# A change to a kernel

A Trainium2 kernel in raw Bass. Each change is traced through the code before it is run; then its result is given, and at the end why.

## The inputs

From the reference program:

~~~python
kernel_name = 'mk_recurrent_d1_jaxref_r8_f9bd36'
~~~

The reference program's inputs, by name, type and shape:

~~~text
L0_attn_x: float32 [1, 2048, 128]
L0_attn_w_qkv: float32 [3072, 128]
L0_attn_w_fproj: float32 [64, 32]
L0_attn_b_fproj: float32 [64]
L0_attn_w_out: float32 [128, 1024]
L0_attn_b_out: float32 [128]
L0_ffn_router_w: float32 [128, 64]
L0_ffn_router_b: float32 [64]
L0_ffn_w1: float32 [64, 128, 32]
L0_ffn_b1: float32 [64, 32]
L0_ffn_w2: float32 [64, 32, 128]
L0_ffn_b2: float32 [64, 128]
L0_ffn_sw1: float32 [2, 128, 256]
L0_ffn_sb1: float32 [2, 256]
L0_ffn_sw2: float32 [2, 256, 128]
L0_ffn_sb2: float32 [2, 128]
~~~

## The kernel

This version passes the check below. Parts that the changes do not touch are left out, as marked.

~~~python
from contextlib import ExitStack
import numpy as np
import concourse.bass as bass
from concourse import mybir
F32 = mybir.dt.float32
F32R = mybir.dt.float32r
F16 = mybir.dt.float16
U32 = mybir.dt.uint32
ALU = mybir.AluOpType
ACT = mybir.ActivationFunctionType
AX = mybir.AxisListType
RMAX = bass.bass_isa.ReduceOp.absmax
P = 128
N = 2048
D = 128
NT = N // P
H = 16
DH = 64
PAIRS = H // 2
QC = 512
NQ = N // QC
QT = QC // P
STEPS = N // (2 * P)
UNITS = 2 * NQ
PAIR_STEPS = UNITS * STEPS
PF = 4
KC = N // 512
LEAD = 3
WCOLS = 5 * DH
E = 64
TOPK = 8
HID = 2560
NB = HID // P
NBR = 2048 // P
EPS = 1e-5
SCALE = DH ** -0.5
VW = 2 * DH + 2
OW = 2 * DH + 1
DMA = 16
MOVES = 18
MAX_AT = 2
PROJ_AT = (0, 3, 7, 9)
ROT_AT = (1, 5, 8, 11)
V_AT = (15, 23)
SPLIT_AT = 24
def dve_low(L):
    return 512 if 2 <= L % (NQ * STEPS) < 17 else 384
# ... lines 48 to 69 left out
PRE = head_items() + max_items(0) + [("turn_max", 0)] + max_items(1)[:2 * (STEPS - MAX_AT)]
A1 = len(PRE) + sum(len(items(0, s, False)) for s in range(STEPS))
AP = sum(len(items(U, s, False)) for U in range(1, UNITS + 1) for s in range(STEPS))
def program(nc, x, w_head, wqkv_all, wf, bf, four, cos, sin, w_out, b_out, rw, rb, w1, b1, w2, b2, sb2,
            expand, eye, out):
    ctx = ExitStack()
    with ctx:
        def sb(name, shape, dt, where=ctx):
            return where.enter_context(nc.sbuf_tensor(name, shape, dt))
        def sem(name):
            return ctx.enter_context(nc.semaphore(name))
        gate = sb("gate", [P, NT, D], F32)
        xh16 = sb("xh16", [P, N], F16)
        xl16 = sb("xl16", [P, N], F16)
        cos_sb = sb("cos_sb", [P, N], F32)
        sin_sb = sb("sin_sb", [P, N], F32)
        fenc = sb("fenc", [P, N], F32)
        eye_sb = sb("eye_sb", [P, P], F32)
        bout_sb = sb("bout_sb", [P, D], F32)
        wmax = sb("wmax", [P, 4], F32)
        early = ExitStack()
        x_sb = sb("x_sb", [P, NT, D], F32, early)
        xn = sb("xn", [P, NT, D], F32, early)
        x_hi = sb("x_hi", [P, N], F32R, early)
        x_lo = sb("x_lo", [P, N], F32R, early)
        stats = sb("stats", [P, NT, 6], F32, early)
        mv = sb("mv", [P, NT, 2], F32, early)
        rs = sb("rs", [P, 4, NT], F32, early)
        wqkv_sb = sb("wqkv_sb", [P, 3 * H * DH], F32, early)
        four_sb = sb("four_sb", [32, N], F32, early)
        wf_sb = sb("wf_sb", [32, P], F32, early)
        bf_sb = sb("bf_sb", [P, 1], F32, early)
        rw_sb = sb("rw_sb", [P, E], F32, early)
        rw_hi = sb("rw_hi", [P, E], F32R, early)
        rw_lo = sb("rw_lo", [P, E], F32R, early)
        rb_sb = sb("rb_sb", [P, E], F32, early)
        logit = sb("logit", [P, NT, E], F32, early)
# ... lines 107 to 110 left out
        cwt = sb("cwt", [P, NT, 2, E], F32, early)
        cw = sb("cw", [P, N], F32R, early)
        ex_in = sb("ex_in", [P, NBR, P], F32, early)
        ex = sb("ex", [P, NBR, P], F32R, early)
        w1_sb = sb("w1_sb", [P, HID], F32, early)
        w1_hi = sb("w1_hi", [P, HID], F32R, early)
        w1_lo = sb("w1_lo", [P, HID], F32R, early)
        b1_sb = sb("b1_sb", [P, NB], F32, early)
        w2_sb = sb("w2_sb", [P, NB, D], F32, early)
        b2_sb = sb("b2_sb", [P, D], F32, early)
        b2_hi = sb("b2_hi", [P, D], F32R, early)
        b2_lo = sb("b2_lo", [P, D], F32R, early)
        sb2_sb = sb("sb2_sb", [P, 2], F32, early)
        sb2_sum = sb("sb2_sum", [P, 1], F32, early)
        act_h = sb("act_h", [P, 2, 512], F32, early)
        hid = sb("hid", [P, 2, 512], F32, early)
        gate_t = sb("gate_t", [P, 512], F32, early)
        early.close()
# ... lines 129 to 153 left out
        ps_s = ctx.enter_context(nc.psum_tensor("ps_s", [P, 2, 2, 512], F32))
        ps_a = ctx.enter_context(nc.psum_tensor("ps_a", [P, 2, 512], F32))
        ps_o = ctx.enter_context(nc.psum_tensor("ps_o", [P, 2, 512], F32))
        ld_again = sem("ld_again")
        ld_x, ld_mlp, ld_pos = sem("ld_x"), sem("ld_mlp"), sem("ld_pos")
        dve_seq = sem("dve_seq")
        var_ready, std_ready = sem("var_ready"), sem("std_ready")
        xn_ready, xt_ready, x_split = sem("xn_ready"), sem("xt_ready"), sem("x_split")
        fenc_ready = sem("fenc_ready")
        wmax_ready, wvall_ready = sem("wmax_ready"), sem("wvall_ready")
        logit_ready, shifted, exps = sem("logit_ready"), sem("shifted"), sem("exps")
        cw_tok, cw_turned, cw_ready = sem("cw_tok"), sem("cw_turned"), sem("cw_ready")
        h_ready, c_ready, sil_ready = sem("h_ready"), sem("c_ready"), sem("sil_ready")
        hid_ready, y_done = sem("hid_ready"), sem("y_done")
        gate_sil, gate_turned, gate_done = sem("gate_sil"), sem("gate_turned"), sem("gate_done")
        w_loaded, w_high, w_split = sem("w_loaded"), sem("w_high"), sem("w_split")
# ... lines 170 to 179 left out
        MLP_LOADS = 13
# ... lines 181 to 184 left out
        def _(sp):
            sp.dma_start(x_sb[:], x[0].rearrange("(t p) d -> p t d", p=P)).then_inc(ld_x, DMA)
            sp.dma_start(eye_sb[:], eye).then_inc(ld_x, DMA)
            for dst, src in ((rw_sb, rw), (rb_sb, rb), (wf_sb, wf), (bf_sb, bf), (four_sb, four),
                             (wqkv_sb, wqkv_all), (w1_sb, w1), (b1_sb, b1), (ex_in, expand), (w2_sb, w2),
                             (b2_sb, b2), (sb2_sb, sb2), (bout_sb, b_out)):
                sp.dma_start(dst[:], src).then_inc(ld_mlp, DMA)
            sp.dma_start(cos_sb[:], cos).then_inc(ld_pos, DMA)
            sp.dma_start(sin_sb[:], sin).then_inc(ld_pos, DMA)
            sp.wait_ge(gate_done, 4)
            sp.dma_start(w_in[:], w_head[0]).then_inc(w_loaded, DMA)
            def move(first, end, a, chunks):
                sp.wait_ge(lo_done, chunks + end)
                c = slice(first * 512, end * 512)
                for dst, src, p0 in ((qm1[a][0:DH, c], qk_hi, 0), (qm1[a][DH:P, c], qk_lo, 0),
                                     (km1[a][0:DH, c], qk_hi, DH), (km1[a][DH:P, c], qk_hi, DH),
                                     (qm2[a][0:DH, c], qk_hi, 0), (km2[a][0:DH, c], qk_lo, DH)):
                    sp.dma_start(dst.bitcast(F32), src[p0:p0 + DH, c].bitcast(F32)).then_inc(moved, DMA)
            def max_row(U, consumed):
                a, qc = (U // NQ) % 2, U % NQ
                sp.wait_ge(aux_free, consumed)
                for part in range(2):
                    sp.dma_start(qm2[a][DH + part:DH + part + 1, qc * QC:(qc + 1) * QC].bitcast(F32)
# ... lines 208 to 244 left out
            sp.wait_ge(pl_dve, PAIRS * PAIR_STEPS)
            sp.wait_ge(pl_pool, PAIRS * PAIR_STEPS)
            sp.dma_start(x_again, x[0].rearrange("(t p) d -> p t d", p=P)).then_inc(ld_again, DMA)
            for c in range(NQ):
                sp.wait_ge(fin, c + 1)
                sp.dma_start(out_v[:, QT * c:QT * c + QT, :], o_sb[:, QT * c:QT * c + QT, :]).then_inc(stored, DMA)
            sp.wait_ge(stored, NQ * DMA)
        @block.tensor
        def _(pe):
            mm = nc.tensor.matmul
            def mm3(dst, s_hi, s_lo, m_hi, m_lo, start=True, stop=True):
                mm(dst, s_hi, m_hi, start=start, stop=False)
                mm(dst, s_lo, m_hi, start=False, stop=False)
                return mm(dst, s_hi, m_lo, start=False, stop=stop)
            pe.wait_ge(ld_x, 2 * DMA)
            for c in range(4):
                pe.wait_ge(xn_ready, c + 1)
                for i in range(4):
                    last = nc.tensor.transpose(ps_s[:, c // 2, c % 2, i * P:(i + 1) * P], xn[:, 4 * c + i, :], eye_sb[:])
                last.then_inc(xt_ready, 1)
            pe.wait_ge(x_split, 4)
            pe.wait_ge(ld_mlp, MLP_LOADS * DMA)
            for c in range(4):
                mm(ps_s[:, c // 2, c % 2, :], wf_sb[:], four_sb[:, c * 512:(c + 1) * 512], start=True, stop=True)\
                    .then_inc(fenc_ready, 1)
            pe.wait_ge(dve_seq, 1)
            for i in range(NT):
                dst = ps_o[:, i // 8, (i % 8) * E:(i % 8 + 1) * E]
# ... lines 273 to 276 left out
            pe.wait_ge(cw_tok, 1)
            for c in range(4):
                if c >= 2:
                    pe.wait_ge(cw_ready, c - 1)
                for i in range(4):
                    last = nc.tensor.transpose(ps_a[:, c % 2, i * P:(i + 1) * P], cwt[:, 4 * c + i, :, :], eye_sb[:])
                last.then_inc(cw_turned, 1)
            pe.wait_ge(cw_ready, 4)
            with pe.Fori(0, 4) as tc:
                tok = bass.ts(tc, 512)
                def down(j):
                    if j < NBR:
                        pe.wait_ge(hid_ready, tc * NBR + (j + 1))
                    else:
                        pe.wait_ge(sil_ready, tc * NB + (j + 1))
                    mm(ps_o[:, 0, :], w2_sb[:, j, :], hid[:, j % 2, :], start=False, stop=(j == NB - 1))\
                        .then_inc(y_done, 1)
                mm(ps_o[:, 0, :], b2_hi[:], cw[:, tok], start=True, stop=False)
                mm(ps_o[:, 0, :], b2_lo[:], cw[:, tok], start=False, stop=False)
                for j in range(NB):
                    if j >= 2:
                        pe.wait_ge(sil_ready, tc * NB + (j - 1))
                    c = slice(j * P, (j + 1) * P)
                    mm3(ps_s[:, j % 2, 0, :], w1_hi[:, c], w1_lo[:, c], x_hi[:, tok], x_lo[:, tok]).then_inc(h_ready, 1)
                    if j < NBR:
                        mm(ps_s[:, j % 2, 1, :], ex[:, j, :], cw[:, tok], start=True, stop=True).then_inc(c_ready, 1)
                    if j >= 1:
                        down(j - 1)
                down(NB - 1)
                pe.wait_ge(gate_sil, tc + 1)
                for i in range(4):
                    last = nc.tensor.transpose(ps_a[:, 0, i * P:(i + 1) * P], gate_t[:, i * P:(i + 1) * P], eye_sb[:])
                last.then_inc(gate_turned, 1)
            pe.wait_ge(gate_done, 4)
            def aux(it, k, g, hn, wo_count, turned):
                kind, bank = it[0], k % 2
                dst = ps_a[:, bank, :]
                if k >= 2:
                    pe.wait_ge(aux_free, k - 1 + AP * g)
                if kind == "max":
                    _, U, qt, kc = it
                    a, qc = (U // NQ) % 2, U % NQ
                    if qc == 0 and qt == 0 and kc == 0:
                        pe.wait_ge(moved, DMA * MOVES * (U // NQ + 1) + 2 * DMA * MOVES * g)
                    q0 = qc * QC + qt * P
                    last = mm(dst, qm1[a][:, q0:q0 + P], km1[a][:, kc * 512:(kc + 1) * 512], start=True, stop=True)
                elif kind == "turn_max":
                    U = it[1]
                    pe.wait_ge(max_ready, U + 1 + UNITS * g)
                    last = mm(ps_a[0:QT, bank, 0:P], max_n[:, U % 2, :], eye_sb[:], start=True, stop=True)
                elif kind in ("proj", "rot"):
                    if it == ("proj", 0):
                        pe.wait_ge(w_split, hn + 1)
                    w = slice(0, P) if kind == "proj" else slice(P, 2 * P)
                    t = slice(it[1] * 512, (it[1] + 1) * 512)
                    last = mm3(dst, w_hi[:, w], w_lo[:, w], xh16[:, t], xl16[:, t])
                elif kind == "v":
                    for i in range(8):
                        t = slice((8 * it[1] + i) * P, (8 * it[1] + i + 1) * P)
                        last = mm3(dst[:, i * DH:(i + 1) * DH], xh16[:, t], xl16[:, t], w_hi[:, 2 * P:], w_lo[:, 2 * P:])
                elif kind == "turn_o":
                    pe.wait_ge(o_ready, NQ + it[1] + 1 + UNITS * g)
                    for i in range(QT):
                        last = nc.tensor.transpose(dst[:, i * P:(i + 1) * P], o_sb[:, QT * it[1] + i, :], eye_sb[:])
                else:
                    pe.wait_ge(aux_free, turned + AP * g)
                    pe.wait_ge(wo_loaded, wo_count)
                    for i in range(QT):
                        last = mm(dst[:, i * P:(i + 1) * P], ot_sb[:, i * P:(i + 1) * P], wo_sb[:], start=True, stop=True)
                last.then_inc(aux_ready, 1)
            def scores(L, i, g):
                U = L // STEPS
# ... lines 349 to 361 left out
            def times_v(L, n, g):
                U = L // STEPS
# ... lines 364 to 385 left out
            def unit(U, g, k, last):
                turned = 0
                for s in range(STEPS):
                    L = U * STEPS + s
# ... lines 390 to 421 left out
        def _(act):
            act.wait_ge(var_ready, 1)
            nc.scalar.activation(rs[:, 1, :], rs[:, 0, :], ACT.Sqrt).then_inc(std_ready, 1)
            act.wait_ge(shifted, 1)
            nc.scalar.activation(prob[:], logit[:], ACT.Exp).then_inc(exps, 1)
            act.wait_ge(cw_ready, 4)
            with act.Fori(0, 4) as tc:
                for j in range(NB):
                    act.wait_ge(h_ready, tc * NB + (j + 1))
                    if j < NBR:
                        if j >= 2:
                            act.wait_ge(hid_ready, tc * NBR + (j - 1))
                        dst = act_h[:, j % 2, :]
                    else:
                        act.wait_ge(y_done, tc * NB + (j - 1))
                        dst = hid[:, j % 2, :]
                    nc.scalar.activation(dst, ps_s[:, j % 2, 0, :], ACT.Silu, bias=b1_sb[:, j:j + 1]).then_inc(sil_ready, 1)
                act.wait_ge(y_done, tc * NB + NB)
                nc.scalar.activation(gate_t[:], ps_o[:, 0, :], ACT.Silu, bias=sb2_sum[:, 0:1]).then_inc(gate_sil, 1)
            act.wait_ge(gate_done, 4)
            def exp_step(L, g):
                act.wait_ge(s_ready, L + 1 + PAIR_STEPS * g)
                if L >= PF:
                    act.wait_ge(pl_dve, L - PF + 1 + PAIR_STEPS * g)
                    act.wait_ge(pl_pool, L - PF + 1 + PAIR_STEPS * g)
                if L >= 4:
                    act.wait_ge(pv_done, L - 3 + PAIR_STEPS * g)
                nc.scalar.activation(pf[:, L % PF, :].rearrange("p (i q) -> p i q", i=2), ps_s[:, L % 2, :, :],
                                     ACT.Exp, scale=SCALE)
                nc.scalar.activation(ph[:, L % 4, :].rearrange("p (i q) -> p i q", i=2), ps_s[:, L % 2, :, :],
                                     ACT.Exp, scale=SCALE).then_inc(probs_ready, 1)
            def high_part(c, hn, first):
                if c == 0 and not first:
                    act.wait_ge(moved, DMA * MOVES * hn)
# ... lines 456 to 462 left out
            def unit(U, g, last):
                for s in range(STEPS):
                    L = U * STEPS + s
# ... lines 466 to 484 left out
        def _(dve):
            V = nc.vector
            seq = [0]
            def link(ins):
                seq[0] += 1
                ins.then_inc(dve_seq, 1)
                dve.wait_ge(dve_seq, seq[0])
            dve.wait_ge(ld_mlp, MLP_LOADS * DMA)
            V.tensor_copy(rw_hi[:], rw_sb[:]).then_inc(w_high, 1)
            dve.wait_ge(w_high, 1)
            link(V.tensor_tensor(rw_lo[:], rw_sb[:], rw_hi[:].bitcast(F32), ALU.subtract))
            dve.wait_ge(ld_x, 2 * DMA)
            for i in range(NT):
                st = V.bn_stats(stats[:, i, :], x_sb[:, i, :])
# ... lines 499 to 501 left out
            link(st)
            V.tensor_scalar(rs[:, 0, :], mv[:, :, 1], EPS, None, ALU.add).then_inc(var_ready, 1)
            dve.wait_ge(std_ready, 1)
            link(V.reciprocal(rs[:, 2, :], rs[:, 1, :]))
# ... lines 506 to 509 left out
            for i in range(NT):
                ins = V.tensor_scalar(xn[:, i, :], x_sb[:, i, :], mv[:, i, 0:1], rs[:, 1, i:i + 1], ALU.subtract, ALU.mult)
                if i % 4 == 3:
                    ins.then_inc(xn_ready, 1)
            for c in range(4):
                dve.wait_ge(xt_ready, c + 1)
                t = slice(c * 512, (c + 1) * 512)
                link(V.tensor_copy(x_hi[:, t], ps_s[:, c // 2, c % 2, :]))
                V.tensor_tensor(x_lo[:, t], ps_s[:, c // 2, c % 2, :], x_hi[:, t].bitcast(F32), ALU.subtract)
                link(V.tensor_copy(xh16[:, t], ps_s[:, c // 2, c % 2, :]))
                V.tensor_tensor(xl16[:, t], ps_s[:, c // 2, c % 2, :], xh16[:, t], ALU.subtract).then_inc(x_split, 1)
            link(V.tensor_copy(w1_hi[:], w1_sb[:]))
            V.tensor_tensor(w1_lo[:], w1_sb[:], w1_hi[:].bitcast(F32), ALU.subtract)
            V.tensor_copy(ex[:], ex_in[:])
            link(V.tensor_copy(b2_hi[:], b2_sb[:]))
            V.tensor_tensor(b2_lo[:], b2_sb[:], b2_hi[:].bitcast(F32), ALU.subtract)
            V.tensor_tensor(sb2_sum[:], sb2_sb[:, 0:1], sb2_sb[:, 1:2], ALU.add)
            for c in range(4):
                dve.wait_ge(fenc_ready, c + 1)
                V.tensor_scalar(fenc[:, c * 512:(c + 1) * 512], ps_s[:, c // 2, c % 2, :], bf_sb[:, 0:1], None, ALU.add)
            V.tensor_reduce(wmax[:, 0:1], wqkv_sb[:], AX.X, ALU.max, apply_absolute_value=True).then_inc(wmax_ready, 1)
            dve.wait_ge(logit_ready, 1)
            for b in range(2):
                ins = V.tensor_tensor(logit[:, 8 * b:8 * b + 8, :], ps_o[:, b, :].rearrange("p (t e) -> p t e", t=8),
# ... lines 534 to 551 left out
            for i in range(2):
                ins = V.tensor_tensor(cwt[:, :, i, :], logit[:], rstat[:, 4, :].unsqueeze(2).to_broadcast([P, NT, E]), ALU.mult)
            ins.then_inc(cw_tok, 1)
            for c in range(4):
                dve.wait_ge(cw_turned, c + 1)
                t = slice(c * 512, (c + 1) * 512)
                link(V.tensor_copy(cw[:, t], ps_a[:, c % 2, :]))
                V.tensor_tensor(cw[E:, t], ps_a[E:, c % 2, :], cw[E:, t].bitcast(F32), ALU.subtract).then_inc(cw_ready, 1)
            with dve.Fori(0, 4) as tc:
                for j in range(NBR):
                    dve.wait_ge(sil_ready, tc * NB + (j + 1))
                    dve.wait_ge(c_ready, tc * NBR + (j + 1))
                    if j >= 2:
                        dve.wait_ge(y_done, tc * NB + (j - 1))
                    V.tensor_tensor(hid[:, j % 2, :], ps_s[:, j % 2, 1, :], act_h[:, j % 2, :], ALU.mult)\
                        .then_inc(hid_ready, 1)
                dve.wait_ge(gate_turned, tc + 1)
                V.tensor_copy(gate[:, bass.ts(tc, 4), :], ps_a[:, 0, :].rearrange("p (t d) -> p t d", t=4))\
                    .then_inc(gate_done, 1)
            dve.wait_ge(gate_done, 4)
            dve.wait_ge(ld_pos, 2 * DMA)
            dve.wait_ge(wvall_ready, 1)
# ... lines 574 to 577 left out
            def split_weights(hn):
                dve.wait_ge(w_loaded, DMA * (hn + 1))
                V.tensor_scalar(w_hi[:], w_in[:], wmax[:, 3:4], None, ALU.mult).then_inc(w_high, 1)
                dve.wait_ge(w_high, hn + 2)
                V.scalar_tensor_tensor(out=w_lo[:], in0=w_in[:], scalar=wmax[:, 3:4], in1=w_hi[:],
                                       op0=ALU.mult, op1=ALU.subtract).then_inc(w_split, 1)
            def combine_max(U, g, k):
                dve.wait_ge(aux_free, k)
                V.tensor_reduce(max_n[:, U % 2, :], max_p[:, U % 2, :, :], AX.X, ALU.max, negate=True).then_inc(max_ready, 1)
            def low_probs(L, g):
                dve.wait_ge(probs_ready, L + 1 + PAIR_STEPS * g)
                c = slice(0, dve_low(L))
                V.tensor_tensor(pl[:, L % 4, c], pf[:, L % PF, c], ph[:, L % 4, c], ALU.subtract).then_inc(pl_dve, 1)
            def aux(it, k, g, hn, first, vpar):
                kind = it[0]
# ... lines 593 to 597 left out
                elif kind == "turn_max":
                    U = it[1]
# ... lines 600 to 631 left out
            def unit(U, g, k, last):
                hd = U // NQ
                hn = hd + 1 + 2 * g
                for s in range(STEPS):
                    L = U * STEPS + s
# ... lines 637 to 671 left out
            for it in (("turn_o", NQ - 1), ("out_proj", NQ - 1)):
                aux(it, k, PAIRS - 1, 0, False, 0)
                k += 1
            dve.wait_ge(ld_again, DMA)
            dve.wait_ge(aux_free, k + AP * (PAIRS - 1))
            for c in range(NQ):
# ... lines 678 to 681 left out
                link(V.tensor_tensor(s_acc[:, t, :], s_acc[:, t, :], gate[:, t, :], ALU.mult))
                V.tensor_tensor(o_sb[:, t, :], s_acc[:, t, :], x_again[:, t, :], ALU.add).then_inc(fin, 1)
        @block.gpsimd
        def _(pool):
            G = nc.gpsimd
            pool.wait_ge(wmax_ready, 1)
            G.partition_all_reduce(wmax[:, 1:2], wmax[:, 0:1], P, RMAX).then_inc(wvall_ready, 1)
            pool.wait_ge(wvall_ready, 1)
            pool.wait_ge(gate_done, 4)
            for a in range(2):
                G.memset(km2[a][DH:DH + 2, :].bitcast(F32), 1.0).then_inc(const_ready, 1)
                pool.wait_ge(const_ready, 2 * a + 1)
                G.memset(v_sb[a][:, :, DH:DH + 1], 1.0).then_inc(const_ready, 1)
                pool.wait_ge(const_ready, 2 * a + 2)
            def rope_add(c, hn, k):
                pool.wait_ge(aux_free, k)
                G.tensor_tensor(turn2[:, c % 2, :], turn2[:, c % 2, :], fenc[:, c * 512:(c + 1) * 512], ALU.add).then_inc(rope_a, 1)
                pool.wait_ge(rope_a, 4 * hn + c + 1)
                G.tensor_tensor(turn1[:, c % 2, :], turn1[:, c % 2, :], turn2[:, c % 2, :], ALU.add).then_inc(rope_sum, 1)
            def low_part(c, hn):
                pool.wait_ge(hi_done, 4 * hn + c + 1)
                G.tensor_tensor(qk_lo[:, c * 512:(c + 1) * 512], turn1[:, c % 2, :],
                                qk_hi[:, c * 512:(c + 1) * 512].bitcast(F32), ALU.subtract).then_inc(lo_done, 1)
# ... lines 705 to 718 left out
            def unit(U, g, k, last):
# ... lines 720 to 723 left out
                for s in range(STEPS):
                    L = U * STEPS + s
# ... lines 726 to 759 left out
def constants():
    freqs = (10000.0 ** (-np.arange(0, DH, 2, dtype=np.float64) / DH)).astype(np.float32)
    pos = np.arange(N, dtype=np.float32)[:, None]
    ang = (pos * freqs).astype(np.float64)
    cos = np.repeat(np.cos(ang), 2, axis=1).T.astype(np.float32)
    sin = np.repeat(np.sin(ang), 2, axis=1).T.astype(np.float32)
    sin[:DH // 2] *= -1
    ff = (pos * np.arange(1, 17, dtype=np.float32)).astype(np.float64)
    four = np.concatenate([np.sin(ff), np.cos(ff)], axis=1).T.astype(np.float32)
    expand = np.zeros((P, NBR, P), np.float32)
    for j in range(NBR):
        for c in range(P):
            expand[4 * j + c // 32, j, c] = expand[E + 4 * j + c // 32, j, c] = 1
    return {"cos": np.concatenate([cos, cos]), "sin": np.concatenate([sin, sin]), "four": four,
            "expand": expand, "eye": np.eye(P, dtype=np.float32)}
def kernel(**inputs):
# ... lines 776 to 783 left out
    w1 = _np.concatenate([i["ffn_w1"].transpose(1, 0, 2).reshape(D, -1), i["ffn_sw1"].transpose(1, 0, 2).reshape(D, -1)], axis=1)
    b1 = _np.concatenate([i["ffn_b1"].reshape(-1), i["ffn_sb1"].reshape(-1)]).reshape(NB, P).T
    w2 = _np.concatenate([i["ffn_w2"].reshape(-1, D), i["ffn_sw2"].reshape(-1, D)]).reshape(NB, P, D).transpose(1, 0, 2)
    wf = i["attn_w_fproj"].T
    bf = i["attn_b_fproj"][:, None]
    c = constants()
    arrays = {
# ... lines 791 to 793 left out
        "b_out": _np.tile(i["attn_b_out"], (P, 1)), "rw": i["ffn_router_w"],
        "rb": _np.tile(i["ffn_router_b"], (P, 1)), "w1": w1, "b1": b1, "w2": w2,
# ... lines 796 to 799 left out
    args = [nc.dram_tensor(k, v.shape, _mybir.dt.from_np(v.dtype), kind="ExternalInput").ap() for k, v in arrays.items()]
    args.append(nc.dram_tensor("out", (1, N, D), _mybir.dt.float32, kind="ExternalOutput").ap())
# ... lines 802 to 805 left out
~~~

## The check

Each version is built for the chip and then run in the instruction-level simulator with its race detector on. The run must end, and the outputs must be finite and agree with the reference within bounds. A version can fail by a data race, a semaphore race, a deadlock, NaN or inf, wrong values, a read of memory that it has not written, or a refusal by the build. The simulator fills memory that was never written with NaN and refuses most reads of bytes that still belong to an earlier tile.

## Change 1, to the kernel above

~~~diff
--- before.py
+++ after.py
@@ -32,6 +32,9 @@
 HID = 2560
 NB = HID // P
 NBR = 2048 // P
+NBS = NB - NBR
+SHARED = NQ * NBS
+DOWN = 3
 EPS = 1e-5
 SCALE = DH ** -0.5
 VW = 2 * DH + 2
@@ -88,15 +91,11 @@
         bout_sb = sb("bout_sb", [P, D], F32)
         wmax = sb("wmax", [P, 4], F32)
         early = ExitStack()
-        x_sb = sb("x_sb", [P, NT, D], F32, early)
-        xn = sb("xn", [P, NT, D], F32, early)
         x_hi = sb("x_hi", [P, N], F32R, early)
         x_lo = sb("x_lo", [P, N], F32R, early)
         stats = sb("stats", [P, NT, 6], F32, early)
         mv = sb("mv", [P, NT, 2], F32, early)
         rs = sb("rs", [P, 4, NT], F32, early)
-        wqkv_sb = sb("wqkv_sb", [P, 3 * H * DH], F32, early)
-        four_sb = sb("four_sb", [32, N], F32, early)
         wf_sb = sb("wf_sb", [32, P], F32, early)
         bf_sb = sb("bf_sb", [P, 1], F32, early)
         rw_sb = sb("rw_sb", [P, E], F32, early)
@@ -108,23 +107,32 @@
         rest = sb("rest", [P, NT, E], F32, early)
         top = sb("top", [P, NT, TOPK], F32, early)
         rstat = sb("rstat", [P, 5, NT], F32, early)
-        cwt = sb("cwt", [P, NT, 2, E], F32, early)
         cw = sb("cw", [P, N], F32R, early)
-        ex_in = sb("ex_in", [P, NBR, P], F32, early)
         ex = sb("ex", [P, NBR, P], F32R, early)
-        w1_sb = sb("w1_sb", [P, HID], F32, early)
         w1_hi = sb("w1_hi", [P, HID], F32R, early)
         w1_lo = sb("w1_lo", [P, HID], F32R, early)
         b1_sb = sb("b1_sb", [P, NB], F32, early)
-        w2_sb = sb("w2_sb", [P, NB, D], F32, early)
+        w2_hi = sb("w2_hi", [P, HID], F32R, early)
+        w2_lo = sb("w2_lo", [P, HID], F32R, early)
         b2_sb = sb("b2_sb", [P, D], F32, early)
         b2_hi = sb("b2_hi", [P, D], F32R, early)
         b2_lo = sb("b2_lo", [P, D], F32R, early)
         sb2_sb = sb("sb2_sb", [P, 2], F32, early)
         sb2_sum = sb("sb2_sum", [P, 1], F32, early)
-        act_h = sb("act_h", [P, 2, 512], F32, early)
-        hid = sb("hid", [P, 2, 512], F32, early)
+        with ExitStack() as over:
+            ex_in = sb("ex_in", [P, NBR, P], F32, over)
+        hid = sb("hid", [P, 4, 512], F32, early)
         gate_t = sb("gate_t", [P, 512], F32, early)
+        with ExitStack() as over:
+            four_sb = sb("four_sb", [32, N], F32, over)
+        cwt = sb("cwt", [P, NT, 2, E], F32, early)
+        with ExitStack() as over:
+            xn = sb("xn", [P, NT, D], F32, over)
+            w1_sb = sb("w1_sb", [P, HID], F32, over)
+            w2_sb = sb("w2_sb", [P, HID], F32, over)
+        hid_hi = sb("hid_hi", [P, 4, 512], F32R, early)
+        hid_lo = sb("hid_lo", [P, 4, 512], F32R, early)
+        wqkv_sb = sb("wqkv_sb", [P, 3 * H * DH], F32, early)
         early.close()
         qm1 = [sb(f"qm1_{a}", [P, N], F32R) for a in range(2)]
         km1 = [sb(f"km1_{a}", [P, N], F32R) for a in range(2)]
@@ -152,19 +160,28 @@
         ot_sb = sb("ot_sb", [P, QC], F32)
         s_acc = sb("s_acc", [P, NT, D], F32)
         ps_s = ctx.enter_context(nc.psum_tensor("ps_s", [P, 2, 2, 512], F32))
+        with ExitStack() as over:
+            ps_y = over.enter_context(nc.psum_tensor("ps_y", [P, N], F32))
         ps_a = ctx.enter_context(nc.psum_tensor("ps_a", [P, 2, 512], F32))
         ps_o = ctx.enter_context(nc.psum_tensor("ps_o", [P, 2, 512], F32))
         ld_again = sem("ld_again")
-        ld_x, ld_mlp, ld_pos = sem("ld_x"), sem("ld_mlp"), sem("ld_pos")
+        ld_x = [sem(f"ld_x{c}") for c in range(4)]
+        ld_eye, ld_small, ld_w1, ld_w2, ld_ex = sem("ld_eye"), sem("ld_small"), sem("ld_w1"), sem("ld_w2"), sem("ld_ex")
+        ld_pos, ld_wqkv = sem("ld_pos"), sem("ld_wqkv")
         dve_seq = sem("dve_seq")
         var_ready, std_ready = sem("var_ready"), sem("std_ready")
-        xn_ready, xt_ready, x_split = sem("xn_ready"), sem("xt_ready"), sem("x_split")
-        fenc_ready = sem("fenc_ready")
+        xn_ready, xt_ready = sem("xn_ready"), sem("xt_ready")
+        x_high, x_split = sem("x_high"), sem("x_split")
+        rw_high, rw_split, b2_high, b2_split = sem("rw_high"), sem("rw_split"), sem("b2_high"), sem("b2_split")
+        mlp_high, mlp_split = sem("mlp_high"), sem("mlp_split")
+        ex_ready = sem("ex_ready")
+        fenc_ready, fenc_done = sem("fenc_ready"), sem("fenc_done")
         wmax_ready, wvall_ready = sem("wmax_ready"), sem("wvall_ready")
         logit_ready, shifted, exps = sem("logit_ready"), sem("shifted"), sem("exps")
-        cw_tok, cw_turned, cw_ready = sem("cw_tok"), sem("cw_turned"), sem("cw_ready")
+        cw_tok, cw_turned, cw_high, cw_ready = sem("cw_tok"), sem("cw_turned"), sem("cw_high"), sem("cw_ready")
         h_ready, c_ready, sil_ready = sem("h_ready"), sem("c_ready"), sem("sil_ready")
         hid_ready, y_done = sem("hid_ready"), sem("y_done")
+        high_shared, high_routed, low_ready = sem("high_shared"), sem("high_routed"), sem("low_ready")
         gate_sil, gate_turned, gate_done = sem("gate_sil"), sem("gate_turned"), sem("gate_done")
         w_loaded, w_high, w_split = sem("w_loaded"), sem("w_high"), sem("w_split")
         wo_loaded = sem("wo_loaded")
@@ -177,20 +194,26 @@
         pv_done, acc_copied = sem("pv_done"), sem("acc_copied")
         rec_ready, osum_ready, o_ready = sem("rec_ready"), sem("osum_ready"), sem("o_ready")
         const_ready, fin, stored = sem("const_ready"), sem("fin"), sem("stored")
-        MLP_LOADS = 13
+        SMALL = 8
         x_again = pf[:, 0:2, :].rearrange("p a (t d) -> p (a t) d", d=D)
         out_v = out[0].rearrange("(t p) d -> p t d", p=P)
         block = ctx.enter_context(nc.Block())
         @block.sync
         def _(sp):
-            sp.dma_start(x_sb[:], x[0].rearrange("(t p) d -> p t d", p=P)).then_inc(ld_x, DMA)
-            sp.dma_start(eye_sb[:], eye).then_inc(ld_x, DMA)
-            for dst, src in ((rw_sb, rw), (rb_sb, rb), (wf_sb, wf), (bf_sb, bf), (four_sb, four),
-                             (wqkv_sb, wqkv_all), (w1_sb, w1), (b1_sb, b1), (ex_in, expand), (w2_sb, w2),
-                             (b2_sb, b2), (sb2_sb, sb2), (bout_sb, b_out)):
-                sp.dma_start(dst[:], src).then_inc(ld_mlp, DMA)
-            sp.dma_start(cos_sb[:], cos).then_inc(ld_pos, DMA)
-            sp.dma_start(sin_sb[:], sin).then_inc(ld_pos, DMA)
+            x_v = x[0].rearrange("(t p) d -> p t d", p=P)
+            for c in range(4):
+                sp.dma_start(gate[:, 4 * c:4 * c + 4, :], x_v[:, 4 * c:4 * c + 4, :]).then_inc(ld_x[c], DMA)
+            sp.dma_start(eye_sb[:], eye).then_inc(ld_eye, DMA)
+            for dst, src in ((rw_sb, rw), (rb_sb, rb), (wf_sb, wf), (bf_sb, bf), (four_sb, four), (b1_sb, b1),
+                             (b2_sb, b2), (sb2_sb, sb2)):
+                sp.dma_start(dst[:], src).then_inc(ld_small, DMA)
+            sp.dma_start(w1_sb[:], w1).then_inc(ld_w1, DMA)
+            sp.dma_start(w2_sb[:], w2).then_inc(ld_w2, DMA)
+            sp.dma_start(ex_in[:], expand).then_inc(ld_ex, DMA)
+            for dst, src in ((cos_sb, cos), (sin_sb, sin), (bout_sb, b_out)):
+                sp.dma_start(dst[:], src).then_inc(ld_pos, DMA)
+            sp.wait_ge(mlp_split, 2)
+            sp.dma_start(wqkv_sb[:], wqkv_all).then_inc(ld_wqkv, DMA)
             sp.wait_ge(gate_done, 4)
             sp.dma_start(w_in[:], w_head[0]).then_inc(w_loaded, DMA)
             def move(first, end, a, chunks):
@@ -256,57 +279,95 @@
                 mm(dst, s_hi, m_hi, start=start, stop=False)
                 mm(dst, s_lo, m_hi, start=False, stop=False)
                 return mm(dst, s_hi, m_lo, start=False, stop=stop)
-            pe.wait_ge(ld_x, 2 * DMA)
+            pe.wait_ge(ld_eye, DMA)
             for c in range(4):
                 pe.wait_ge(xn_ready, c + 1)
                 for i in range(4):
-                    last = nc.tensor.transpose(ps_s[:, c // 2, c % 2, i * P:(i + 1) * P], xn[:, 4 * c + i, :], eye_sb[:])
+                    last = nc.tensor.transpose(ps_y[:, c * 512 + i * P:c * 512 + (i + 1) * P], xn[:, 4 * c + i, :], eye_sb[:])
                 last.then_inc(xt_ready, 1)
-            pe.wait_ge(x_split, 4)
-            pe.wait_ge(ld_mlp, MLP_LOADS * DMA)
-            for c in range(4):
-                mm(ps_s[:, c // 2, c % 2, :], wf_sb[:], four_sb[:, c * 512:(c + 1) * 512], start=True, stop=True)\
-                    .then_inc(fenc_ready, 1)
-            pe.wait_ge(dve_seq, 1)
+            pe.wait_ge(rw_split, 1)
             for i in range(NT):
-                dst = ps_o[:, i // 8, (i % 8) * E:(i % 8 + 1) * E]
+                if i % 4 == 0:
+                    pe.wait_ge(x_split, i // 4 + 1)
+                dst = ps_s[:, i // 8, 1, (i % 8) * E:(i % 8 + 1) * E]
                 t = slice(i * P, (i + 1) * P)
                 mm3(dst, x_hi[:, t], x_lo[:, t], rw_hi[:], rw_lo[:], stop=False)
                 last = mm(dst, x_lo[:, t], rw_lo[:], start=False, stop=True)
             last.then_inc(logit_ready, 1)
+            pe.wait_ge(ld_small, SMALL * DMA)
+            for c in range(4):
+                mm(ps_y[:, c * 512:(c + 1) * 512], wf_sb[:], four_sb[:, c * 512:(c + 1) * 512], start=True, stop=True)\
+                    .then_inc(fenc_ready, 1)
+            def up(tc, j, n):
+                if not (isinstance(n, int) and n < 2):
+                    pe.wait_ge(sil_ready, n - 1)
+                c = slice(j * P, (j + 1) * P)
+                tok = bass.ts(tc, 512)
+                mm3(ps_s[:, j % 2, 0, :], w1_hi[:, c], w1_lo[:, c], x_hi[:, tok], x_lo[:, tok]).then_inc(h_ready, 1)
+                if j < NBR:
+                    if not (isinstance(n, int) and n < SHARED + 2):
+                        pe.wait_ge(hid_ready, n - (SHARED + 1))
+                    mm(ps_s[:, j % 2, 1, :], ex[:, j, :], cw[:, tok], start=True, stop=True).then_inc(c_ready, 1)
+            def down(tc, j, n):
+                if isinstance(n, int) and n < SHARED and n % NBS == 0:
+                    pe.wait_ge(fenc_done, n // NBS + 1)
+                pe.wait_ge(low_ready, n + 1)
+                c = slice(j * P, (j + 1) * P)
+                mm3(ps_y[:, bass.ts(tc, 512)], w2_hi[:, c], w2_lo[:, c], hid_hi[:, j % 4, :], hid_lo[:, j % 4, :],
+                    start=(j == NBR), stop=(j == NBR - 1)).then_inc(y_done, 1)
+            def down_b2(tc):
+                mm(ps_y[:, bass.ts(tc, 512)], b2_hi[:], cw[:, bass.ts(tc, 512)], start=False, stop=False)
+                mm(ps_y[:, bass.ts(tc, 512)], b2_lo[:], cw[:, bass.ts(tc, 512)], start=False, stop=False)
+            def turn_gate(tc):
+                pe.wait_ge(gate_sil, tc + 1)
+                for i in range(4):
+                    last = mm(ps_y[:, bass.ds(tc * 512 + i * P, P)], gate_t[:, i * P:(i + 1) * P], eye_sb[:], start=True, stop=True)
+                last.then_inc(gate_turned, 1)
+            pe.wait_ge(mlp_split, 2)
+            pe.wait_ge(fenc_done, 4)
+            for i in range(NBS):
+                up(0, NBR + i, i)
+                if i >= DOWN:
+                    down(0, NBR + i - DOWN, i - DOWN)
+            with pe.Fori(0, NQ - 1) as t:
+                for i in range(NBS):
+                    up(t + 1, NBR + i, t * NBS + (NBS + i))
+                    if i < DOWN:
+                        down(t, NB - DOWN + i, t * NBS + (NBS + i - DOWN))
+                    else:
+                        down(t + 1, NBR + i - DOWN, t * NBS + (NBS + i - DOWN))
             pe.wait_ge(cw_tok, 1)
             for c in range(4):
                 if c >= 2:
                     pe.wait_ge(cw_ready, c - 1)
                 for i in range(4):
-                    last = nc.tensor.transpose(ps_a[:, c % 2, i * P:(i + 1) * P], cwt[:, 4 * c + i, :, :], eye_sb[:])
+                    last = nc.tensor.transpose(ps_s[:, c % 2, 1, i * P:(i + 1) * P], cwt[:, 4 * c + i, :, :], eye_sb[:])
                 last.then_inc(cw_turned, 1)
             pe.wait_ge(cw_ready, 4)
-            with pe.Fori(0, 4) as tc:
-                tok = bass.ts(tc, 512)
-                def down(j):
-                    if j < NBR:
-                        pe.wait_ge(hid_ready, tc * NBR + (j + 1))
+            pe.wait_ge(ex_ready, 1)
+            pe.wait_ge(b2_split, 1)
+            for j in range(NBR):
+                up(0, j, SHARED + j)
+                if j < DOWN:
+                    down(NQ - 1, NB - DOWN + j, SHARED - DOWN + j)
+                else:
+                    if j == DOWN:
+                        down_b2(0)
+                    down(0, j - DOWN, SHARED + j - DOWN)
+            with pe.Fori(0, NQ - 1) as t:
+                for j in range(NBR):
+                    up(t + 1, j, t * NBR + (SHARED + NBR + j))
+                    if j < DOWN:
+                        down(t, NBR - DOWN + j, t * NBR + (SHARED + NBR + j - DOWN))
                     else:
-                        pe.wait_ge(sil_ready, tc * NB + (j + 1))
-                    mm(ps_o[:, 0, :], w2_sb[:, j, :], hid[:, j % 2, :], start=False, stop=(j == NB - 1))\
-                        .then_inc(y_done, 1)
-                mm(ps_o[:, 0, :], b2_hi[:], cw[:, tok], start=True, stop=False)
-                mm(ps_o[:, 0, :], b2_lo[:], cw[:, tok], start=False, stop=False)
-                for j in range(NB):
-                    if j >= 2:
-                        pe.wait_ge(sil_ready, tc * NB + (j - 1))
-                    c = slice(j * P, (j + 1) * P)
-                    mm3(ps_s[:, j % 2, 0, :], w1_hi[:, c], w1_lo[:, c], x_hi[:, tok], x_lo[:, tok]).then_inc(h_ready, 1)
-                    if j < NBR:
-                        mm(ps_s[:, j % 2, 1, :], ex[:, j, :], cw[:, tok], start=True, stop=True).then_inc(c_ready, 1)
-                    if j >= 1:
-                        down(j - 1)
-                down(NB - 1)
-                pe.wait_ge(gate_sil, tc + 1)
-                for i in range(4):
-                    last = nc.tensor.transpose(ps_a[:, 0, i * P:(i + 1) * P], gate_t[:, i * P:(i + 1) * P], eye_sb[:])
-                last.then_inc(gate_turned, 1)
+                        if j == DOWN:
+                            down_b2(t + 1)
+                        down(t + 1, j - DOWN, t * NBR + (SHARED + NBR + j - DOWN))
+                    if j == 6:
+                        turn_gate(t)
+            for j in range(NBR - DOWN, NBR):
+                down(NQ - 1, j, SHARED + (NQ - 1) * NBR + j)
+            turn_gate(NQ - 1)
             pe.wait_ge(gate_done, 4)
             def aux(it, k, g, hn, wo_count, turned):
                 kind, bank = it[0], k % 2
@@ -422,22 +483,55 @@
         def _(act):
             act.wait_ge(var_ready, 1)
             nc.scalar.activation(rs[:, 1, :], rs[:, 0, :], ACT.Sqrt).then_inc(std_ready, 1)
+            act.wait_ge(ld_w1, DMA)
+            nc.scalar.activation(w1_hi[:], w1_sb[:], ACT.Copy).then_inc(mlp_high, 1)
+            act.wait_ge(ld_w2, DMA)
+            nc.scalar.activation(w2_hi[:], w2_sb[:], ACT.Copy).then_inc(mlp_high, 1)
+            for c in range(4):
+                act.wait_ge(xt_ready, c + 1)
+                t = slice(c * 512, (c + 1) * 512)
+                nc.scalar.activation(x_hi[:, t], ps_y[:, t], ACT.Copy).then_inc(x_high, 1)
+                nc.scalar.activation(xh16[:, t], ps_y[:, t], ACT.Copy).then_inc(x_high, 1)
+            act.wait_ge(ld_small, SMALL * DMA)
+            for c in range(4):
+                act.wait_ge(fenc_ready, c + 1)
+                nc.scalar.activation(fenc[:, c * 512:(c + 1) * 512], ps_y[:, c * 512:(c + 1) * 512], ACT.Identity,
+                                     bias=bf_sb[:, 0:1]).then_inc(fenc_done, 1)
             act.wait_ge(shifted, 1)
             nc.scalar.activation(prob[:], logit[:], ACT.Exp).then_inc(exps, 1)
-            act.wait_ge(cw_ready, 4)
-            with act.Fori(0, 4) as tc:
-                for j in range(NB):
-                    act.wait_ge(h_ready, tc * NB + (j + 1))
-                    if j < NBR:
-                        if j >= 2:
-                            act.wait_ge(hid_ready, tc * NBR + (j - 1))
-                        dst = act_h[:, j % 2, :]
-                    else:
-                        act.wait_ge(y_done, tc * NB + (j - 1))
-                        dst = hid[:, j % 2, :]
-                    nc.scalar.activation(dst, ps_s[:, j % 2, 0, :], ACT.Silu, bias=b1_sb[:, j:j + 1]).then_inc(sil_ready, 1)
-                act.wait_ge(y_done, tc * NB + NB)
-                nc.scalar.activation(gate_t[:], ps_o[:, 0, :], ACT.Silu, bias=sb2_sum[:, 0:1]).then_inc(gate_sil, 1)
+            def silu(j, n):
+                act.wait_ge(h_ready, n + 1)
+                if not (isinstance(n, int) and n < 4):
+                    act.wait_ge(low_ready, n - 3)
+                nc.scalar.activation(hid[:, j % 4, :], ps_s[:, j % 2, 0, :], ACT.Silu, bias=b1_sb[:, j:j + 1])\
+                    .then_inc(sil_ready, 1)
+            def high_hidden(j, n):
+                act.wait_ge(sil_ready, n + 1)
+                if not (isinstance(n, int) and n < 4):
+                    act.wait_ge(y_done, n - 3)
+                nc.scalar.activation(hid_hi[:, j % 4, :], hid[:, j % 4, :], ACT.Copy).then_inc(high_shared, 1)
+            def silu_gate(tc):
+                act.wait_ge(y_done, tc * NBR + (SHARED + NBR))
+                if not (isinstance(tc, int) and tc == 0):
+                    act.wait_ge(gate_turned, tc)
+                nc.scalar.activation(gate_t[:], ps_y[:, bass.ts(tc, 512)], ACT.Silu, bias=sb2_sum[:, 0:1]).then_inc(gate_sil, 1)
+            act.wait_ge(ex_ready, 1)
+            for i in range(NBS):
+                silu(NBR + i, i)
+                high_hidden(NBR + i, i)
+            with act.Fori(0, NQ - 1) as t:
+                for i in range(NBS):
+                    silu(NBR + i, t * NBS + (NBS + i))
+                    high_hidden(NBR + i, t * NBS + (NBS + i))
+            act.wait_ge(b2_split, 1)
+            for j in range(NBR):
+                silu(j, SHARED + j)
+            with act.Fori(0, NQ - 1) as t:
+                for j in range(NBR):
+                    silu(j, t * NBR + (SHARED + NBR + j))
+                    if j == 4:
+                        silu_gate(t)
+            silu_gate(NQ - 1)
             act.wait_ge(gate_done, 4)
             def exp_step(L, g):
                 act.wait_ge(s_ready, L + 1 + PAIR_STEPS * g)
@@ -489,13 +583,10 @@
                 seq[0] += 1
                 ins.then_inc(dve_seq, 1)
                 dve.wait_ge(dve_seq, seq[0])
-            dve.wait_ge(ld_mlp, MLP_LOADS * DMA)
-            V.tensor_copy(rw_hi[:], rw_sb[:]).then_inc(w_high, 1)
-            dve.wait_ge(w_high, 1)
-            link(V.tensor_tensor(rw_lo[:], rw_sb[:], rw_hi[:].bitcast(F32), ALU.subtract))
-            dve.wait_ge(ld_x, 2 * DMA)
             for i in range(NT):
-                st = V.bn_stats(stats[:, i, :], x_sb[:, i, :])
+                if i % 4 == 0:
+                    dve.wait_ge(ld_x[i // 4], DMA)
+                st = V.bn_stats(stats[:, i, :], gate[:, i, :])
             link(st)
             for i in range(NT):
                 st = V.bn_aggr(mv[:, i, :], stats[:, i, :])
@@ -508,29 +599,28 @@
             link(V.tensor_scalar(rs[:, 3, :], rs[:, 1, :], -0.5, 1.5, ALU.mult, ALU.add))
             link(V.tensor_tensor(rs[:, 1, :], rs[:, 3, :], rs[:, 2, :], ALU.mult))
             for i in range(NT):
-                ins = V.tensor_scalar(xn[:, i, :], x_sb[:, i, :], mv[:, i, 0:1], rs[:, 1, i:i + 1], ALU.subtract, ALU.mult)
+                ins = V.tensor_scalar(xn[:, i, :], gate[:, i, :], mv[:, i, 0:1], rs[:, 1, i:i + 1], ALU.subtract, ALU.mult)
                 if i % 4 == 3:
                     ins.then_inc(xn_ready, 1)
+            dve.wait_ge(ld_small, SMALL * DMA)
+            V.tensor_copy(rw_hi[:], rw_sb[:]).then_inc(rw_high, 1)
+            V.tensor_copy(b2_hi[:], b2_sb[:]).then_inc(b2_high, 1)
+            V.tensor_tensor(sb2_sum[:], sb2_sb[:, 0:1], sb2_sb[:, 1:2], ALU.add)
+            dve.wait_ge(rw_high, 1)
+            V.tensor_tensor(rw_lo[:], rw_sb[:], rw_hi[:].bitcast(F32), ALU.subtract).then_inc(rw_split, 1)
+            dve.wait_ge(b2_high, 1)
+            V.tensor_tensor(b2_lo[:], b2_sb[:], b2_hi[:].bitcast(F32), ALU.subtract).then_inc(b2_split, 1)
             for c in range(4):
-                dve.wait_ge(xt_ready, c + 1)
                 t = slice(c * 512, (c + 1) * 512)
-                link(V.tensor_copy(x_hi[:, t], ps_s[:, c // 2, c % 2, :]))
-                V.tensor_tensor(x_lo[:, t], ps_s[:, c // 2, c % 2, :], x_hi[:, t].bitcast(F32), ALU.subtract)
-                link(V.tensor_copy(xh16[:, t], ps_s[:, c // 2, c % 2, :]))
-                V.tensor_tensor(xl16[:, t], ps_s[:, c // 2, c % 2, :], xh16[:, t], ALU.subtract).then_inc(x_split, 1)
-            link(V.tensor_copy(w1_hi[:], w1_sb[:]))
-            V.tensor_tensor(w1_lo[:], w1_sb[:], w1_hi[:].bitcast(F32), ALU.subtract)
-            V.tensor_copy(ex[:], ex_in[:])
-            link(V.tensor_copy(b2_hi[:], b2_sb[:]))
-            V.tensor_tensor(b2_lo[:], b2_sb[:], b2_hi[:].bitcast(F32), ALU.subtract)
-            V.tensor_tensor(sb2_sum[:], sb2_sb[:, 0:1], sb2_sb[:, 1:2], ALU.add)
-            for c in range(4):
-                dve.wait_ge(fenc_ready, c + 1)
-                V.tensor_scalar(fenc[:, c * 512:(c + 1) * 512], ps_s[:, c // 2, c % 2, :], bf_sb[:, 0:1], None, ALU.add)
-            V.tensor_reduce(wmax[:, 0:1], wqkv_sb[:], AX.X, ALU.max, apply_absolute_value=True).then_inc(wmax_ready, 1)
+                dve.wait_ge(x_high, 2 * c + 1)
+                V.tensor_tensor(x_lo[:, t], ps_y[:, t], x_hi[:, t].bitcast(F32), ALU.subtract)
+                dve.wait_ge(x_high, 2 * c + 2)
+                V.tensor_tensor(xl16[:, t], ps_y[:, t], xh16[:, t], ALU.subtract).then_inc(x_split, 1)
+            dve.wait_ge(ld_ex, DMA)
+            V.tensor_copy(ex[:], ex_in[:]).then_inc(ex_ready, 1)
             dve.wait_ge(logit_ready, 1)
             for b in range(2):
-                ins = V.tensor_tensor(logit[:, 8 * b:8 * b + 8, :], ps_o[:, b, :].rearrange("p (t e) -> p t e", t=8),
+                ins = V.tensor_tensor(logit[:, 8 * b:8 * b + 8, :], ps_s[:, b, 1, :].rearrange("p (t e) -> p t e", t=8),
                                       rb_sb[:].unsqueeze(1).to_broadcast([P, 8, E]), ALU.add)
             link(ins)
             link(V.tensor_reduce(rstat[:, 0, :], logit[:], AX.X, ALU.max))
@@ -549,27 +639,40 @@
             V.tensor_tensor(logit[:], prob[:], rest[:], ALU.subtract)
             link(V.tensor_reduce(rstat[:, 3, :], top[:], AX.X, ALU.add))
             link(V.reciprocal(rstat[:, 4, :], rstat[:, 3, :]))
+            dve.wait_ge(fenc_done, 4)
             for i in range(2):
                 ins = V.tensor_tensor(cwt[:, :, i, :], logit[:], rstat[:, 4, :].unsqueeze(2).to_broadcast([P, NT, E]), ALU.mult)
             ins.then_inc(cw_tok, 1)
             for c in range(4):
                 dve.wait_ge(cw_turned, c + 1)
                 t = slice(c * 512, (c + 1) * 512)
-                link(V.tensor_copy(cw[:, t], ps_a[:, c % 2, :]))
-                V.tensor_tensor(cw[E:, t], ps_a[E:, c % 2, :], cw[E:, t].bitcast(F32), ALU.subtract).then_inc(cw_ready, 1)
-            with dve.Fori(0, 4) as tc:
+                V.tensor_copy(cw[:, t], ps_s[:, c % 2, 1, :]).then_inc(cw_high, 1)
+                dve.wait_ge(cw_high, c + 1)
+                V.tensor_tensor(cw[E:, t], ps_s[E:, c % 2, 1, :], cw[E:, t].bitcast(F32), ALU.subtract).then_inc(cw_ready, 1)
+            dve.wait_ge(ld_wqkv, DMA)
+            V.tensor_reduce(wmax[:, 0:1], wqkv_sb[:], AX.X, ALU.max, apply_absolute_value=True).then_inc(wmax_ready, 1)
+            def weigh(j, n):
+                m = n - SHARED
+                dve.wait_ge(sil_ready, n + 1)
+                dve.wait_ge(c_ready, m + 1)
+                V.tensor_tensor(hid[:, j % 4, :], ps_s[:, j % 2, 1, :], hid[:, j % 4, :], ALU.mult).then_inc(hid_ready, 1)
+                dve.wait_ge(hid_ready, m + 1)
+                dve.wait_ge(y_done, n - 3)
+                V.tensor_copy(hid_hi[:, j % 4, :], hid[:, j % 4, :]).then_inc(high_routed, 1)
+            def keep_gate(tc):
+                dve.wait_ge(gate_turned, tc + 1)
+                V.tensor_copy(gate[:, bass.ts(tc, 4), :], ps_y[:, bass.ts(tc, 512)].rearrange("p (t d) -> p t d", t=4))\
+                    .then_inc(gate_done, 1)
+            for j in range(NBR):
+                weigh(j, SHARED + j)
+            with dve.Fori(0, NQ - 1) as t:
                 for j in range(NBR):
-                    dve.wait_ge(sil_ready, tc * NB + (j + 1))
-                    dve.wait_ge(c_ready, tc * NBR + (j + 1))
-                    if j >= 2:
-                        dve.wait_ge(y_done, tc * NB + (j - 1))
-                    V.tensor_tensor(hid[:, j % 2, :], ps_s[:, j % 2, 1, :], act_h[:, j % 2, :], ALU.mult)\
-                        .then_inc(hid_ready, 1)
-                dve.wait_ge(gate_turned, tc + 1)
-                V.tensor_copy(gate[:, bass.ts(tc, 4), :], ps_a[:, 0, :].rearrange("p (t d) -> p t d", t=4))\
-                    .then_inc(gate_done, 1)
+                    weigh(j, t * NBR + (SHARED + NBR + j))
+                    if j == 7:
+                        keep_gate(t)
+            keep_gate(NQ - 1)
             dve.wait_ge(gate_done, 4)
-            dve.wait_ge(ld_pos, 2 * DMA)
+            dve.wait_ge(ld_pos, 3 * DMA)
             dve.wait_ge(wvall_ready, 1)
             link(V.tensor_scalar(wmax[:, 2:3], wmax[:, 1:2], 2.0 ** -100, None, ALU.max))
             link(V.tensor_single_scalar(wmax[:, 2:3].bitcast(U32), wmax[:, 2:3].bitcast(U32), 0x7F800000, ALU.bitwise_and))
@@ -684,9 +787,24 @@
         @block.gpsimd
         def _(pool):
             G = nc.gpsimd
+            for i, (lo, w, hi) in enumerate(((w1_lo, w1_sb, w1_hi), (w2_lo, w2_sb, w2_hi))):
+                pool.wait_ge(mlp_high, i + 1)
+                G.tensor_tensor(lo[:], w[:], hi[:].bitcast(F32), ALU.subtract).then_inc(mlp_split, 1)
+            def low_hidden(j):
+                G.tensor_tensor(hid_lo[:, j % 4, :], hid[:, j % 4, :], hid_hi[:, j % 4, :].bitcast(F32), ALU.subtract)\
+                    .then_inc(low_ready, 1)
+            pool.wait_ge(mlp_split, 2)
+            with pool.Fori(0, NQ) as t:
+                for i in range(NBS):
+                    pool.wait_ge(high_shared, t * NBS + (i + 1))
+                    low_hidden(i)
             pool.wait_ge(wmax_ready, 1)
             G.partition_all_reduce(wmax[:, 1:2], wmax[:, 0:1], P, RMAX).then_inc(wvall_ready, 1)
             pool.wait_ge(wvall_ready, 1)
+            with pool.Fori(0, NQ) as t:
+                for j in range(NBR):
+                    pool.wait_ge(high_routed, t * NBR + (j + 1))
+                    low_hidden(j)
             pool.wait_ge(gate_done, 4)
             for a in range(2):
                 G.memset(km2[a][DH:DH + 2, :].bitcast(F32), 1.0).then_inc(const_ready, 1)
@@ -783,7 +901,7 @@
     w_head = _np.concatenate([w[0], w[1], w[0][:, swap], w[1][:, swap], w[2]], axis=1).transpose(0, 2, 1)
     w1 = _np.concatenate([i["ffn_w1"].transpose(1, 0, 2).reshape(D, -1), i["ffn_sw1"].transpose(1, 0, 2).reshape(D, -1)], axis=1)
     b1 = _np.concatenate([i["ffn_b1"].reshape(-1), i["ffn_sb1"].reshape(-1)]).reshape(NB, P).T
-    w2 = _np.concatenate([i["ffn_w2"].reshape(-1, D), i["ffn_sw2"].reshape(-1, D)]).reshape(NB, P, D).transpose(1, 0, 2)
+    w2 = _np.concatenate([i["ffn_w2"].reshape(-1, D), i["ffn_sw2"].reshape(-1, D)]).reshape(NB, P, D).transpose(1, 0, 2).reshape(P, HID)
     wf = i["attn_w_fproj"].T
     bf = i["attn_b_fproj"][:, None]
     c = constants()
~~~

### Trace

1. The diff, in order.
 - Constants: NBS = 4, SHARED = 16, DOWN = 3.
 - SBUF: x_sb and act_h go and x lands in gate. ex_in overlays hid, four_sb overlays cwt, and xn/w1_sb/w2_sb overlay hid_hi/hid_lo/wqkv_sb. w2_hi/lo are new.
 - PSUM: ps_y [P, 2048] overlays ps_a and ps_o.
 - Semaphores: ld_mlp is split into several; rw_high, b2_high, x_high, mlp_high, cw_high, high_shared, high_routed, low_ready, fenc_done and others are new.
 - SP: loads reordered, wqkv after mlp_split 2.
 - PE: logits in ps_s banks 1 and 3, a pipelined MLP of up/down with lag 3.
 - Act: copies of w1, w2 and x, fenc, silu, high_hidden, silu_gate.
 - DVE: x_sb reads become gate; the rw split moves to rw_high/rw_split; cw, weigh, keep_gate.
 - Pool: low parts of w1, w2 and hid.
 - Host: w2 reshaped to (P, HID).

2. Overlay sizes per partition. ex_in is 16*128*4 = 8192 B, and hid is 4*512*4 = 8192 B. four_sb is 8192 B and cwt is 16*2*64*4 = 8192 B. xn 8192 + w1_sb 10240 + w2_sb 10240 = 28672 B, against hid_hi 8192 + hid_lo 8192 + wqkv_sb 12288 = 28672 B. Each overlay matches exactly, and x_sb and act_h are gone, so space is not the question.

3. Is any overlaid byte written too early?
 - hid is first written by `silu` on Act, behind `act.wait_ge(ex_ready, 1)`, which follows the copy that reads ex_in.
 - cwt is written behind `dve.wait_ge(fenc_done, 4)`, after the matmuls that read four_sb.
 - hid_hi lies on xn; Act has already waited for xt_ready 4.
 - hid_lo lies on w1_sb; Pool waits for mlp_split 2.
 - wqkv_sb lies on the tails of w1_sb and on w2_sb; SP waits for mlp_split 2, and each Pool subtract follows the Act copy through mlp_high.
 All ordered.

4. PSUM. ps_y is banks 4 to 7 and ps_s banks 0 to 3. The fenc matmuls overwrite ps_y after PE waited for x_split 4 in the logit loop (i = 12), and x_split follows both Act reads. Logits use banks 1 and 3 while shared `up` uses 0 and 2, so DVE reading logits does not meet PE. The cw transposes wait for cw_tok, and c = 2 and 3 wait for cw_ready 1 and 2. PE waits for fenc_done 4 before the first start=True of `down` into a bank.

5. Act and DVE on one ps_y bank. Act copies x_hi (x_high 2c+1), then copies xh16 from the same bank. DVE passes `dve.wait_ge(x_high, 2 * c + 1)` and reads `ps_y[:, t]` for x_lo. Both may read bank 4+c together. The Trainium skill's PSUM page counts read against read in one bank and quadrant as a collision on the chip. No bytes are altered here, and whether the check flags two reads is not shown; this stays a possible B.

6. MLP pipeline by number. Shared n = 0: `up` has no wait, silu raises sil_ready to 1, high_hidden raises high_shared to 1, Pool raises low_ready to 1, and `down` waits for low_ready 1. n = 4: silu reuses hid slot 0 behind low_ready 1, and hid_hi slot 0 waits for y_done 1. n = 15: high_hidden needs y_done 12, and PE has issued downs 0 to 12 by the end of the shared loop. Routed n = 16, m = 0: slot 0 needs low_ready 13 for hid and y_done 13 for hid_hi, which is n = 12, the previous user. `up` at n = 18 waits for hid_ready 1, the DVE read of the same c bank. The last, n = 79, waits for hid_ready 62. The counts agree.

7. Gate turn. Loop t: downs of token block t finish at j = 2, giving y_done = 32 + 16t. Act waits for that after silu j = 4, whose `up` PE issues independently of the gate. PE turns at j = 6, needing only silu j = 4 before it. DVE keeps the gate at j = 7. No cycle arises. The rewrite of gate_t waits for gate_turned.

8. Pool order: mlp_split, shared low parts, then wmax_ready, then routed low parts. wmax_ready comes from DVE after cw_ready and ld_wqkv, before `weigh`. DVE's cw needs only PE past its shared loops, which Pool serves first. No cycle.

9. Accumulation: `start=(j == NBR)` opens each bank at the first shared block, b2 adds with start=False, and j = 15 stops. Blocks of different tc use different banks. The four turn_gate matmuls with start=True write disjoint columns and do not accumulate. Operand legality: Pool touches only SBUF, and Act writes F32R into SBUF.

10. Waits that belonged to removed lines. The old DVE block had `V.tensor_copy(rw_hi[:], rw_sb[:]).then_inc(w_high, 1)` and `dve.wait_ge(w_high, 1)`. The new one increments rw_high instead. Who else uses w_high? `split_weights(hn)`: it waits for w_loaded at DMA * (hn + 1), does `V.tensor_scalar(w_hi[:], ...).then_inc(w_high, 1)`, then `dve.wait_ge(w_high, hn + 2)`. No hunk touches this function.

11. By number, before the change: the rw_hi copy gives w_high = 1, the first split (hn = 0, on w_loaded 16) gives 2, and the wait is for 2. After it: w_high starts at 0, the first split gives 1, and the wait is still for 2. Could an unseen line supply the missing one? If an old unseen line incremented w_high before this wait, the old wait would have passed without the w_hi write it guards, and the following read of w_hi would race in a version that passes. No hunk adds such an increment either. DVE is the engine that would issue the next split, and it stands in this wait.

12. Consequences: w_split never reaches 1, so PE stops at `pe.wait_ge(w_split, hn + 1)` in `("proj", 0)`; Act and Pool wait on later products, and SP never sees the final counts. This holds on every schedule.

13. The other renamed waits: dve_seq waits are relative inside `link`, and PE's `dve_seq, 1` became rw_split. ld_pos now carries three loads and DVE waits for 3 * DMA. ld_small has eight loads and SMALL = 8. These agree, so w_high alone was left behind.

14. Weighing. The stranded wait on w_high is certain; the shared bank read in step 5 is only possible and depends on what the detector counts. The forecast is a hang at the first weight split after the MLP, with the bank conflict as the alternative.

Verdict before the run: it deadlocks (chance of passing: 3 in 100).

### Result

The version failed with a data race.

~~~text
PsumBankConflict: PSUM bank conflict (core 0): DVE READ(ps_y) and the earlier Activation READ(ps_y) both use PSUM bank 4, partitions 0-31, and nothing orders them: the earlier instruction is Activation instruction #5 and engine DVE is only synchronized with Activation instructions through #4.
Prior Instruction I-5464 : ACT Activation out=[dt.float16@xh16_set:[[2048, 128], [1, 512]]] in=[dt.float32@ps_y_set:[[2048, 128], [1, 512]], 0, 1, 0] func=ActivationFunctionType.Copy  update:S[x_high]++1
Current Instruction I-6789 : DVE TensorTensor wait:S[x_high]>=1 out=[dt.float32r@x_lo_set:[[2048, 128], [1, 512]]] in=[dt.float32@ps_y_set:[[2048, 128], [1, 512]], dt.float32@x_hi_set:[[2048, 128], [1, 512]]] op=AluOpType.subtract 
~~~

## Trying a fix

Step 5 names this fault: Act I-5464 (`xh16`, #5) and DVE I-6789 (`x_lo`) both read bank 4; `x_high>=1` orders DVE only through #4. A repair must wait for 2 * c + 2 first. Steps 10 to 12's stranded `w_high` count needs hn + 1.

~~~diff
--- before.py
+++ after.py
@@ -613,7 +613,6 @@
             for c in range(4):
                 t = slice(c * 512, (c + 1) * 512)
-                dve.wait_ge(x_high, 2 * c + 1)
+                dve.wait_ge(x_high, 2 * c + 2)
                 V.tensor_tensor(x_lo[:, t], ps_y[:, t], x_hi[:, t].bitcast(F32), ALU.subtract)
-                dve.wait_ge(x_high, 2 * c + 2)
                 V.tensor_tensor(xl16[:, t], ps_y[:, t], xh16[:, t], ALU.subtract).then_inc(x_split, 1)
             dve.wait_ge(ld_ex, DMA)
@@ -682,5 +681,5 @@
                 dve.wait_ge(w_loaded, DMA * (hn + 1))
                 V.tensor_scalar(w_hi[:], w_in[:], wmax[:, 3:4], None, ALU.mult).then_inc(w_high, 1)
-                dve.wait_ge(w_high, hn + 2)
+                dve.wait_ge(w_high, hn + 1)
                 V.scalar_tensor_tensor(out=w_lo[:], in0=w_in[:], scalar=wmax[:, 3:4], in1=w_hi[:],
                                        op0=ALU.mult, op1=ALU.subtract).then_inc(w_split, 1)
~~~

With `x_high` at 2 * c + 2, both Act reads of bank 4 + c are complete before DVE reads it; Act may then read only the next bank. Act waits on no `x_split` there, so no cycle arises. The first split now raises `w_high` to 1 and waits for 1. The remaining risk is a later conflict or numerical error in the new MLP that the early stop hid; its counts and overlays agree on recount. Chance of passing: 84 in 100.

The patched version passed the check.

The run confirms that the patched version passes the check; it was not run on a chip. The wait cures the bank fault and gives up the overlap of the `x_lo` subtract with the `xh16` copy of the same chunk. "A repair must wait for 2 * c + 2 first" is too strict: an Act wait for the `x_lo` subtract before the `xh16` copy would order the pair too. The `hn + 1` hunk was not tested alone. It also rests on left-out lines: the calls of `split_weights` are not printed, and step 11 infers that no unseen line supplies the missing count. In the forecast, "Act may then read only the next bank" is false: Act waits for no DVE subtract in that loop and may be several banks ahead.

## Why change 1 failed

The deciding rule is that two engines may not use one PSUM bank and quadrant unordered, reads against reads included; the Trainium skill's PSUM page states it, and the check enforces it. Before the change DVE made both copies and both subtracts, so one engine did all four reads of `ps_s`. A chip would be harmed if the reads overlap: the page measures `PSUM_COLLISION`, with mostly wrong data in colliding reads.

The trace in hindsight. Step 5 found the exact pair and then kept it only as a possible fault: "No bytes are altered here, and whether the check flags two reads is not shown". The first half is no comfort on the chip, since overlapping reads there mostly return wrong data. The second half was a fair open question, which the message now settles. The missing order itself was certain from the printed waits.

Step 14 then called the bank read only possible and ranked the `w_high` hang first because it was certain. It did not ask which comes earlier: the x split runs long before `split_weights`, which comes only after the whole MLP.

Steps 10 and 11 are sound arithmetic. The hang of step 12 was not reached, because the race stopped the check first. The patched version does not have that fault, since its second hunk waits for `hn + 1`.

To carry over. When PSUM accesses move to another engine, check that every two accesses by different engines to one bank and quadrant are ordered, reads included, and not only the copy whose result the other engine needs. Rank two faults by where the program meets them.
